# A change to a kernel

A Trainium2 kernel in raw Bass. Each change is traced through the code before it is run; then its result is given, and at the end why.

## The inputs

From the reference program:

~~~python
kernel_name = 'mk_recurrent_d2_jaxref_r8_4c1522'
~~~

The reference program's inputs, by name, type and shape:

~~~text
L0_attn_x: float32 [8, 512, 256]
L0_attn_Wq: float32 [256, 256]
L0_attn_Wk: float32 [64, 256]
L0_attn_Wv: float32 [64, 256]
L0_attn_Wo: float32 [256, 256]
L0_ffn_W1: float32 [1024, 256]
L0_ffn_W2: float32 [256, 1024]
L0_ffn_W3: float32 [1024, 256]
L1_attn_Wq: float32 [256, 256]
L1_attn_Wk: float32 [256, 256]
L1_attn_Wv: float32 [256, 256]
L1_attn_Wo: float32 [256, 256]
L1_attn_lambda_q1: float32 [8]
L1_attn_lambda_k1: float32 [8]
L1_attn_lambda_q2: float32 [8]
L1_attn_lambda_k2: float32 [8]
L1_attn_subln_weight: float32 [16]
L1_ffn_gate_w: float32 [8, 256]
L1_ffn_gate_bias: float32 [8]
L1_ffn_shared_gw: float32 [704, 256]
L1_ffn_shared_dw: float32 [256, 352]
L1_ffn_up_w: float32 [8, 352, 256]
L1_ffn_down_w: float32 [8, 256, 176]
~~~

## The kernel

This version passes the check below. Parts that the changes do not touch are left out, as marked.

~~~python
import math
from contextlib import ExitStack
import concourse.bass as bass
from concourse import mybir
F32 = mybir.dt.float32
F32R = mybir.dt.float32r
BF16 = mybir.dt.bfloat16
I32 = mybir.dt.int32
ALU = mybir.AluOpType
ACT = mybir.ActivationFunctionType
AX = mybir.AxisListType
P = 128
T = 512
NT = T // P
C = 256
KC = C // P
B = 8
G4 = 4
UNITS = (4, 8)
U0 = (0, UNITS[0])
U_ALL = sum(UNITS)
DH = (16, 8)
DV = 16
NV = (4, 16)
ROWS = (48, 32)
EXP_SCALE = (1.0 / math.sqrt(16), 1.0 / math.sqrt(8))
HT = (8, 14)
J_ALL = sum(HT)
SHARED_T = 3
NE = 8
EH = 176
EPS = 1e-5
LAMBDA_INIT = 0.8 - 0.6 * math.exp(-0.3 * 12)
BIG = 3.0e38
QK_MAX = 1.0e18
RSQRT_MAGIC = 1597463007.0
MROW = P - 1
PACKS = 11
SCORE_PACKS = [(0, g, 1) for g in (2, 3, 0, 1)] + [(1, g, 1) for g in (2, 3, 0, 1)] + [(2, 2, 2), (2, 0, 2), (3, 0, 4)]
BIAS_PACKS = {2: 1, 3: 2, 6: 3, 7: 4, 9: 5, 10: 6}
POOL_PACKS_TO = (2, 6, 9)
MAX_PACKS = [(3, g, 1) for g in range(4)] + [(2, g, 1) for g in range(4)] + [(1, 0, 2), (1, 2, 2), (0, 0, 4)]
PACKS_TO = (4, 8, 10, 11)
SLOPES = [float((2.0 ** -0.5) ** (h + 1)) for h in range(16)]
TILE_IN = {1: 2, 2: 4, 3: 6}
TILE_AFTER = {0: 1, 1: 3, 2: 5, 3: 7, 4: 14, 5: 15, 6: 16, 7: 17, 8: 18, 9: 19, 10: 20, 11: 21}
FRONT_TILES = (8, 9, 10, 11, 12, 13)
UP_SLOTS = 3
RINGS_AHEAD = (0, 1, 2)
UP_EARLY = 8
UP_INSIDE = 9
RMS_STEPS = 17
PROJ = [
# ... lines 54 to 56 left out
PASSES = ((0, 0), (0, 1), (1, 0))
UP_STEPS = KC * len(PASSES)
def layer_of(u):
    return 0 if u < UNITS[0] else 1
def q_slot(u):
    return (0, 1, 1, 0)[u] if u < UNITS[0] else u % 2
def k_slot(u):
    return u if u < UNITS[0] else u % 2
def q_rows(u):
    return 64 * (u // 2)
def last_of_layer(u):
    return u in (UNITS[0] - 1, U_ALL - 1)
def layer_tile(j):
    return (0, j) if j < HT[0] else (1, j - HT[0])
def gate_segments(n):
    r, out = P * n, []
    while r < P * n + P:
        e = r // EH
        m = min(EH * (e + 1), P * n + P) - r
        out.append((e, r - P * n, m))
        r += m
    return out
def gated_layers_kernel(nc, x_in, w0_qk, w0_v, w0_o, w_up, w0_down, w1_qk, w1_v, w1_o, w1_down,
                        w1_gate, gate_bias, lambdas, subln, c_ident, c_hadamard, c_dist, c_causal, out):
    with ExitStack() as ctx:
        def sb(name, shape, dt=F32):
            return ctx.enter_context(nc.sbuf_tensor(name, shape, dt))
        each_batch = {}
        batch = [0]
        def sem(name, each=0):
            s = ctx.enter_context(nc.semaphore(name))
            body_sems.append(s)
            each_batch[s.num] = each
            return s
        def so_far(s, n):
            return n + each_batch[s.num] * batch[0]
        def before(s, n):
            return n + each_batch[s.num] * (batch[0] - 1)
        def clear(sems):
            first, last = sems[0].num, sems[-1].num
            assert last - first + 1 == len(sems)
            nc.sync.sem_clear(range(first, last + 1))
        body_sems = []
        dram = lambda name, shape: nc.dram_tensor(name, shape, F32, kind="Internal").ap()
# ... lines 101 to 115 left out
        causal_bf = sb("causal_bf", [P, G4, P], BF16)
        mask_strip = sb("mask_strip", [P, T], BF16)
        dist = sb("dist", [P, T])
        minus_half = sb("minus_half", [P, 4])
# ... lines 120 to 149 left out
        bank = [ctx.enter_context(nc.psum_tensor(f"bank{i}", [P, 512], F32)) for i in range(8)]
        MX, SC, PV, MISC, FB = bank[0:2], bank[2:4], bank[4], bank[5], bank[6:8]
# ... lines 152 to 165 left out
        s_small = sem("constants_loaded")
        s_mask = sem("masks_ready")
        s_big = sem("other_weights_loaded")
        s_fw = sem("butterflies_done")
# ... lines 170 to 176 left out
        hadamard = tb[:, 0:P]
        causal_f = tb[:, P:2 * P]
        n_ustage = 4
        raw = [(slots[:, 0:2, :].rearrange("p a n -> p (a n)")[:, 0:640], wqk[0], w0_qk),
# ... lines 181 to 201 left out
        packs = (PACKS, PACKS * (U_ALL - 1))
        s_mp, s_mr, s_mT = two("max_scores_in_psum", packs), two("max_reduced", packs), two("max_transposed", turns)
        s_mc, s_mrow = two("max_copied", turns), two("max_row_loaded", (16, 16 * (U_ALL - 1)))
        s_ring = {u: sem(f"ring_of_unit_{u}_loaded", 32) for u in RINGS_AHEAD}
        s_ringn = [sem("ring_even_loaded", 16 * 5 * 4), sem("ring_odd_loaded", 16 * (2 + 5 * 4))]
# ... lines 207 to 240 left out
        def stage(i, part):
            return slots[:, 2 * i + part, :]
        def wait_images(eng, l, tiles):
            for i in range(tiles):
                eng.wait_ge(s_img[l][i], so_far(s_img[l][i], 32))
        def wait_images_before(eng):
            for s in s_img[0]:
                eng.wait_ge(s, before(s, 32))
        def mx(u):
            return (0, 0) if u == 0 else (1, u - 1)
        def third_apart(u):
            return UNITS[0] <= u < U_ALL - 1
        def probs_of(u, kt):
            if kt == 3:
                return probs[:, 1, :, 3 * P:T]
            if kt == 2 and third_apart(u):
                return xn[0][:]
            return probs[:, kt % 2, :, 0:T - P * kt]
        def readers_of_place(u, kt):
            if kt == 0:
                return 4 * (u - 1) + (1 if third_apart(u - 1) else 3)
            if kt == 2 and not third_apart(u):
                return 4 * u + 1
            return 4 * (u - 1) + kt + 1
        def wait_place(eng, u, kt):
            if readers_of_place(u, kt) > 0:
                eng.wait_ge(s_pv, so_far(s_pv, readers_of_place(u, kt)))
        def load_x(sp, t0):
            sp.dma_start(xin[:], x_in[t0, :].rearrange("(t p) c -> p t c", p=P)).then_inc(s_x, 16)
        def write_images(sp, l, tiles):
            for i in tiles:
                is_q, _, m, h0 = PROJ[l][i]
                d = DH[l]
                img = (q_img if is_q else k_img)[l][h0:h0 + m // d]
                sp.wait_ge(s_phi[l], so_far(s_phi[l], i + 1))
                high, low = (slice(0, 2), 2) if is_q else (slice(0, 3, 2), 1)
                rows = img.rearrange("h (d t) n -> (h d) t n", d=d)
                sp.dma_start(rows[:, high, :], stage(i, 0)[0:m, :].unsqueeze(1).to_broadcast([m, 2, T]))\
                    .then_inc(s_img[l][i], 16)
                sp.wait_ge(s_plo[l], so_far(s_plo[l], i + 1))
                sp.dma_start(rows[:, low, :], stage(i, 1)[0:m, :]).then_inc(s_img[l][i], 16)
        def ring_load(sp, u):
            l = layer_of(u)
            w = u - U0[l]
            s, ks = q_slot(u), k_slot(u)
# ... lines 286 to 299 left out
        def wait_ring(eng, u):
            if u == 0:
                eng.wait_ge(s_ring[0], so_far(s_ring[0], 32))
            elif u in RINGS_AHEAD:
                if batch[0]:
                    eng.wait_ge(s_ring[u], before(s_ring[u], 32))
            else:
                first = (4, 3)[u % 2]
                eng.wait_ge(s_ringn[u % 2], so_far(s_ringn[u % 2], 16 * sum(2 if layer_of(i) == 0 else 5 for i in range(first, u + 1, 2))))
        def max_row(sp, u):
            k, n = mx(u)
            sp.wait_ge(s_mc[k], so_far(s_mc[k], n + 1))
            sp.dma_start(qring[layer_of(u)][MROW:MROW + 1, q_slot(u), :, :].rearrange("a g (t n) -> a (g t) n", t=NT)
                         .bitcast(F32), mneg[:].bitcast(F32)).then_inc(s_mrow[k], 16)
        def up_load(sp, j, done=None):
            if j == UP_SLOTS and batch[0]:
                sp.wait_ge(s_ahead, before(s_ahead, 2))
            if j > UP_SLOTS:
                sp.wait_ge(s_u, so_far(s_u, j - UP_SLOTS))
            sp.dma_start(upring[:, j % UP_SLOTS].rearrange("p a h k n -> p (a h k n)").bitcast(F32), up_img[j])\
                .then_inc(done or s_up[j % UP_SLOTS], 16)
        def up_load_next(sp, j):
            if j == 0:
                sp.wait_ge(s_u, so_far(s_u, J_ALL - 1))
            sp.dma_start(upring[:, j].rearrange("p a h k n -> p (a h k n)").bitcast(F32), up_img[j]).then_inc(s_uppre[j], 16)
        def product(out_ap, a, b, part_a, part_b, first=0, count=KC * len(PASSES)):
            steps = [(k, pa, pb) for k in range(KC) for pa, pb in PASSES]
            for n in range(first, first + count):
                k, pa, pb = steps[n]
                last = nc.tensor.matmul(out_ap, part_a(a, pa, k), part_b(b, pb, k), start=(n == 0),
                                        stop=(n == len(steps) - 1))
            return last
        def pe_turn(pe, l, half):
            pe.wait_ge(s_xn[l], so_far(s_xn[l], half + 1))
            if half:
                pe.wait_ge(s_xnlo[l], so_far(s_xnlo[l], KC))
            for k in range(KC):
                for tt in (2 * half, 2 * half + 1):
                    last = nc.tensor.transpose(MX[k][:, tt * P:(tt + 1) * P], xn[l][:, tt, k * P:(k + 1) * P], ident[:])
            last.then_inc(s_xnTp[l], 1)
        def token_half(half):
            return slice(0, T) if half is None else slice(half * T // 2, (half + 1) * T // 2)
        def pe_project(pe, l, i, half=None):
            _, c0, m, _ = PROJ[l][i]
            cols = token_half(half)
            if l == 0 and i == 2:
                pe.wait_ge(s_pc[0], so_far(s_pc[0], 1))
            bk = [[MX[0], MX[1], MX[0]], [SC[0], SC[1], MX[0], MX[1]]][l][i]
            last = product(bk[0:m, cols], wqk[l], xnT[l], lambda w, p, k: w[:, p, k, c0:c0 + m],
                           lambda t, p, k: t[:, p, k, cols])
            if half != 0:
                last.then_inc(s_proj[l], 1)
        def pe_v(pe, l, tts=range(NT)):
            w = DV * NV[l]
            if l == 0:
                pe.wait_ge(s_pc[0], so_far(s_pc[0], 2))
            for tt in tts:
                o = MX[1][:, tt * w:(tt + 1) * w] if l == 0 else (PV, MISC)[tt // 2][:, (tt % 2) * w:(tt % 2 + 1) * w]
                last = product(o, xnT[l], wv[l], lambda t, p, k: t[:, p, k, tt * P:(tt + 1) * P],
                               lambda w_, p, k: w_[:, p, k, :])
            if tt == NT - 1:
                last.then_inc(s_vp[l], 1)
        def pe_max_pack(pe, u, i):
            l, s, ks = layer_of(u), q_slot(u), k_slot(u)
            k, done = mx(u)
            n = PACKS * done + i
            qt, g0, heads = MAX_PACKS[i]
            w = P * (qt + 1)
            if n >= 2:
                pe.wait_ge(s_mr[k], so_far(s_mr[k], n - 1))
            bk = MX[n % 2]
            for g in range(g0, g0 + heads):
                last = nc.tensor.matmul(bk[:, (g - g0) * w:(g - g0 + 1) * w], qring[l][0:MROW, s, g, qt * P:(qt + 1) * P],
                                        kring[l][0:MROW, ks, 0:w], start=True, stop=True)
            if l == 1 and heads == 1:
                last.then_inc(s_mp[k], 1)
                return
            diag = bk[:, 0:heads * w].rearrange("p (g n) -> p g n", g=heads)[:, :, qt * P:w]
            nc.tensor.matmul(diag, ident_bf[:], causal_bf[:, 0:heads, :], start=False, stop=True,
                             skip_group_check=True).then_inc(s_mp[k], 1)
        def pe_max_turn(pe, u):
            k, n = mx(u)
            pe.wait_ge(s_mr[k], so_far(s_mr[k], PACKS * (n + 1)))
            nc.tensor.transpose(MX[n % 2][0:G4 * NT, 0:P], nmax[:, u % 2].rearrange("p g t -> p (g t)"), ident[:])\
                .then_inc(s_mT[k], 1)
        def pe_score_pack(pe, u, i):
            l, s, ks = layer_of(u), q_slot(u), k_slot(u)
            n = PACKS * u + i
            kt, g0, heads = SCORE_PACKS[i]
            w = T - P * kt
            if n >= 2:
                of, j = divmod(n - 2, PACKS)
                if layer_of(of) == 0 and j in BIAS_PACKS:
                    pe.wait_ge(s_bs, so_far(s_bs, len(BIAS_PACKS) * of + BIAS_PACKS[j]))
                else:
                    pe.wait_ge(s_exp, so_far(s_exp, n - 1))
            if i == 0 and u:
                pe.wait_ge(s_mrow[1], so_far(s_mrow[1], 16 * u))
            if n < 2 and batch[0]:
                if i == 0:
                    pe.wait_ge(s_mrow[0], before(s_mrow[0], 16))
                pe.wait_ge(s_gx, before(s_gx, 4))
            nc.tensor.matmul(SC[n % 2][:, 0:heads * w].rearrange("p (g n) -> p g n", g=heads),
                             kring[l][:, ks, kt * P:(kt + 1) * P],
                             qring[l][:, s, g0:g0 + heads, kt * P:T], start=True, stop=True).then_inc(s_sc, 1)
        def pe_pv(pe, u, kt):
            l = layer_of(u)
            if l == 0:
                pe.wait_ge(s_exp, so_far(s_exp, PACKS * u + PACKS_TO[kt]))
                if kt < NT - 1:
                    pe.wait_ge(s_pm2, so_far(s_pm2, 3 * u + kt + 1))
            else:
                pe.wait_ge(s_pm, so_far(s_pm, 4 * (u - U0[1]) + kt + 1))
            if kt == 0 and u:
                pe.wait_ge(s_ot, so_far(s_ot, u))
            for g in range(G4):
                hv = u if l == 0 else 2 * (u - U0[1]) + g // 2
                last = nc.tensor.matmul(PV[32 * g:32 * g + DV + 1, kt * P:T], v[l][:, kt, hv, :],
                                        probs_of(u, kt)[:, g, :], start=(kt == 0),
                                        stop=(kt == NT - 1), skip_group_check=True)
            last.then_inc(s_pv, 1)
        def pe_out_turn(pe, u):
            pe.wait_ge(s_ot, so_far(s_ot, u + 1))
            if u:
                pe.wait_ge(s_on, so_far(s_on, u))
            for tt in range(NT):
                last = nc.tensor.transpose(MISC[:, tt * P:(tt + 1) * P], ot[:, tt * P:(tt + 1) * P], ident[:])
            last.then_inc(s_oTp, 1)
        def pe_up(pe, j, half, first=0, count=UP_STEPS, tokens=None):
            l, _ = layer_tile(j)
            cols = token_half(tokens)
            if first == 0 and tokens != 1:
                pe.wait_ge((s_gu, s_h)[half], so_far((s_gu, s_h)[half], j))
                if j == HT[0]:
                    pe.wait_ge(s_fo, so_far(s_fo, half + 1))
                if half == 0 and j >= UP_SLOTS:
                    pe.wait_ge(s_up[j % UP_SLOTS], so_far(s_up[j % UP_SLOTS], 16 * (j // UP_SLOTS)))
                elif half == 0 and batch[0]:
                    pe.wait_ge(s_uppre[j], before(s_uppre[j], 16))
            last = product(FB[half][:, cols], upring, xnT[l], lambda w, p, k: w[:, j % UP_SLOTS, p, half, k, :],
                           lambda t, p, k: t[:, p, k, cols], first, count)
            if first + count == UP_STEPS and tokens != 0:
                last.then_inc((s_g, s_u)[half], 1)
        def pe_up_ahead(pe, half, first=0, count=UP_STEPS):
            last = product(FB[half][:], upring, xnT[0], lambda w, p, k: w[:, 0, p, half, k, :],
                           lambda t, p, k: t[:, p, k, :], first, count)
            if first + count == UP_STEPS:
                last.then_inc(s_ahead, 1)
        def pe_up_between(pe, j, i, halves=2, packs=PACKS):
            for n in range(UP_STEPS * halves * i // packs, UP_STEPS * halves * (i + 1) // packs):
                pe_up(pe, j + n // (2 * UP_STEPS), n // UP_STEPS % 2, n % UP_STEPS, 1)
        def pe_router(pe, tts):
            for tt in tts:
                last = product(MX[1][:, tt * NE:(tt + 1) * NE], xnT[1], wgate,
                               lambda t, p, k: t[:, p, k, tt * P:(tt + 1) * P], lambda w, p, k: w[:, p, k, :])
            if tt == NT - 1:
                last.then_inc(s_rp, 1)
        def pe_down(pe, l, tt, part=None):
            js = range(HT[l]) if part is None else part
            for j in js:
                if tt == 0 and j == 0:
                    pe.wait_ge(s_gu, so_far(s_gu, (HT[0], J_ALL)[l]))
                    pe.wait_ge(s_h, so_far(s_h, (HT[0], J_ALL)[l] - 1))
                    if l == 1:
                        pe.wait_ge(s_hw, so_far(s_hw, HT[1] - SHARED_T - 1))
                if tt == 0 and j == HT[l] - 1:
                    pe.wait_ge(s_h, so_far(s_h, (HT[0], J_ALL)[l]))
                    if l == 1:
                        pe.wait_ge(s_hw, so_far(s_hw, HT[1] - SHARED_T))
                last = nc.tensor.matmul(FB[tt // 2][:, (tt % 2) * C:(tt % 2 + 1) * C], hbuf[:, j, tt * P:(tt + 1) * P],
                                        wdown[l][:, j, :], start=(j == 0), stop=(j == HT[l] - 1))
            if tt % 2 and js[-1] == HT[l] - 1:
                last.then_inc(s_dn, 1)
        def pe_o_turn(pe, l):
            pe.wait_ge(s_on, so_far(s_on, (UNITS[0], U_ALL)[l]))
            if l == 1:
                pe.wait_ge(s_rm, so_far(s_rm, RMS_STEPS))
            for k in range(KC):
                for tt in range(NT):
                    last = nc.tensor.transpose((PV, MISC)[k][:, tt * P:(tt + 1) * P], o_sb[l][:, tt, k * P:(k + 1) * P],
                                               ident[:])
                last.then_inc(s_oTt, 1)
        def pe_attention_out(pe, l, half):
            pe.wait_ge(s_oTs, so_far(s_oTs, 2 * (l + 1)))
            for tt in (2 * half, 2 * half + 1):
                for k in range(KC):
                    last = nc.tensor.matmul(SC[half][:, (tt % 2) * C:(tt % 2 + 1) * C], oT[:, k, tt * P:(tt + 1) * P],
                                            wo[l][:, k, :], start=(k == 0), stop=(k == KC - 1))
            last.then_inc(s_so, 1)
        def act_turn(act, l, half):
            for k in range(KC):
                act.wait_ge(s_xnTp[l], so_far(s_xnTp[l], half + 1))
                nc.scalar.copy(xnT[l][:, 0, k, half * 256:half * 256 + 256],
                               MX[k][:, half * 256:half * 256 + 256]).then_inc(s_xnhi[l], 1)
        def act_project(act, l, i):
            m = PROJ[l][i][2]
            act.wait_ge(s_pc[l], so_far(s_pc[l], i + 1))
            nc.scalar.copy(stage(i, 0)[0:m, :].bitcast(F32R), stage(i, 1)[0:m, :]).then_inc(s_phi[l], 1)
        def act_v(act, l):
            act.wait_ge(s_vp[l], so_far(s_vp[l], 1))
            if l == 0:
                last = nc.scalar.copy(v[0][:, :, :, 0:DV], MX[1][:, 0:256].rearrange("p (t h d) -> p t h d", t=NT, h=4))
            else:
                for i in range(2):
                    last = nc.scalar.copy(v[1][:, 2 * i:2 * i + 2, :, 0:DV],
                                          (PV, MISC)[i][:].rearrange("p (t h d) -> p t h d", t=2, h=16))
            last.then_inc(s_v[l], 1)
        def act_strips(act, u):
            for g in (2, 3):
                last = nc.scalar.activation(estrip[:, u % 2, g - 2, :], dist[:], ACT.Exp, scale=-SLOPES[4 * u + g])
            last.then_inc(s_es if u else s_es0, 1)
        def act_max_copy(act, u):
            k, n = mx(u)
            act.wait_ge(s_mT[k], so_far(s_mT[k], n + 1))
            if n:
                act.wait_ge(s_mrow[1], so_far(s_mrow[1], 16 * n))
            elif k and batch[0]:
                act.wait_ge(s_mrow[0], before(s_mrow[0], 16))
            nc.scalar.activation(mneg[:], MX[n % 2][0:G4 * NT, 0:P], ACT.Copy,
                                 scale=(1.0, -1.0)[layer_of(u)]).then_inc(s_mc[k], 1)
        def act_exps(act, u, i):
            n = PACKS * u + i
            kt, g0, heads = SCORE_PACKS[i]
            w = T - P * kt
            pr = probs_of(u, kt)[:, g0:g0 + heads, :]
            scores = SC[n % 2][:, 0:heads * w].rearrange("p (g n) -> p g n", g=heads)
            scale = EXP_SCALE[layer_of(u)]
            biased = layer_of(u) == 0 and i in BIAS_PACKS
            if not biased:
                act.wait_ge(s_sc, so_far(s_sc, n + 1))
                wait_place(act, u, kt)
            if u == U0[1] and i == 0:
                wait_images(act, 1, 4)
            if u == 0 and i == 0 and batch[0]:
                wait_images_before(act)
            if biased:
                act.wait_ge(s_bs, so_far(s_bs, len(BIAS_PACKS) * u + BIAS_PACKS[i]))
            nc.scalar.activation(pr, pr if biased else scores, ACT.Exp, scale=scale).then_inc(s_exp, 1)
        def act_tanh(act, j):
            if j:
                act.wait_ge(s_g, so_far(s_g, j))
                act.wait_ge(s_gu, so_far(s_gu, j))
            elif batch[0]:
                act.wait_ge(s_ahead, before(s_ahead, 1))
            if j == HT[0]:
                act.wait_ge(s_fo, so_far(s_fo, 2))
            nc.scalar.activation(tb[:], FB[0][:], ACT.Tanh, scale=0.5).then_inc(s_t, 1)
        def act_tanh_down(act, l, half):
            act.wait_ge(s_dn, so_far(s_dn, 2 * l + half + 1))
            act.wait_ge(s_gu, so_far(s_gu, (HT[0], J_ALL)[l]))
            if half:
                act.wait_ge(s_fo, so_far(s_fo, 2 * l + half))
            nc.scalar.activation(tb[:], FB[half][:], ACT.Tanh, scale=0.5).then_inc(s_t, 1)
        def act_pv_copy(act, u):
            act.wait_ge(s_pv, so_far(s_pv, 4 * (u + 1)))
            if u:
                act.wait_ge(s_oTp, so_far(s_oTp, u))
            nc.scalar.copy(ot[:], PV[:]).then_inc(s_ot, 1)
        def act_o_turn(act, l):
            for k in range(KC):
                act.wait_ge(s_oTt, so_far(s_oTt, 2 * l + k + 1))
                nc.scalar.copy(oT[:, k, :], (PV, MISC)[k][:]).then_inc(s_oTs, 1)
        def dve_norm(dve, l, half):
            dve_stats(dve, l, half)
            dve_apply(dve, l, half)
        def dve_stats(dve, l, half):
            src = (xin, x)[l]
            for tt in (2 * half, 2 * half + 1):
                nc.vector.bn_stats(stats[:, tt, :], src[:, tt, :]).then_inc(s_stat[l], 1)
            dve.wait_ge(s_stat[l], so_far(s_stat[l], 2 * half + 2))
            for tt in (2 * half, 2 * half + 1):
                nc.vector.bn_aggr(mv[:, tt, :], stats[:, tt, :]).then_inc(s_aggr[l], 1)
        def dve_apply(dve, l, half):
            src = (xin, x)[l]
            dve.wait_ge(s_rstd[l], so_far(s_rstd[l], half + 1))
            for tt in (2 * half, 2 * half + 1):
                last = nc.vector.tensor_scalar(xn[l][:, tt, :], src[:, tt, :], mv[:, tt, 0:1], rstd[:, tt:tt + 1],
                                               ALU.subtract, ALU.mult)
            last.then_inc(s_xn[l], 1)
        def pool_norm(pool, l, half):
            tts = slice(2 * half, 2 * half + 2)
            pool.wait_ge(s_aggr[l], so_far(s_aggr[l], 2 * half + 2))
            nc.gpsimd.tensor_scalar(rstd[:, tts], mv[:, tts, 1], EPS, None, ALU.add).then_inc(s_veps[l], 1)
            pool.wait_ge(s_veps[l], so_far(s_veps[l], half + 1))
            nc.gpsimd.tensor_tensor(rstd[:, tts], rstd[:, tts], minus_half[:, 0:2], ALU.pow).then_inc(s_rstd[l], 1)
        def dve_turn(dve, l, half):
            for k in range(KC):
                dve.wait_ge(s_xnhi[l], so_far(s_xnhi[l], 2 * half + k + 1))
                cols = slice(half * 256, half * 256 + 256)
                nc.vector.tensor_tensor(xnT[l][:, 1, k, cols], MX[k][:, cols], xnT[l][:, 0, k, cols].bitcast(F32),
                                        ALU.subtract).then_inc(s_xnlo[l], 1)
        def dve_project(dve, l, i):
            m = PROJ[l][i][2]
            bk = [[MX[0], MX[1], MX[0]], [SC[0], SC[1], MX[0], MX[1]]][l][i]
            dve.wait_ge(s_proj[l], so_far(s_proj[l], i + 1))
            if l == 1:
                nc.vector.tensor_scalar(stage(i, 1)[0:m, :], bk[0:m, :], QK_MAX, -QK_MAX, ALU.min,
                                        ALU.max).then_inc(s_pc[1], 1)
            else:
                nc.vector.tensor_copy(stage(i, 1)[0:m, :], bk[0:m, :]).then_inc(s_pc[0], 1)
        def project_low(engine, eng, l, i):
            m = PROJ[l][i][2]
            eng.wait_ge(s_phi[l], so_far(s_phi[l], i + 1))
            engine.tensor_tensor(stage(i, 1)[0:m, :].bitcast(F32R), stage(i, 1)[0:m, :], stage(i, 0)[0:m, :],
                                 ALU.subtract).then_inc(s_plo[l], 1)
        def dve_maxima(dve, u, i):
            qt, g0, heads = MAX_PACKS[i]
            w = P * (qt + 1)
            k, done = mx(u)
            n = PACKS * done + i
            dve.wait_ge(s_mp[k], so_far(s_mp[k], n + 1))
            if i == 0 and done >= 2:
                dve.wait_ge(s_mT[1], so_far(s_mT[1], done - 1))
            if i == 0 and k == 1 and done < 2 and batch[0]:
                turned = (s_mT[1], s_mT[0])[done]
                dve.wait_ge(turned, before(turned, turns[1 - done]))
            l = layer_of(u)
            if l == 1 and heads == 1:
                scores = MX[n % 2][:, 0:w]
                nc.vector.tensor_tensor_reduce(scores, scores, mask_strip[:, T - w:T], 1.0, -BIG, ALU.add, ALU.max,
                                               nmax[:, u % 2, g0, qt:qt + 1]).then_inc(s_mr[k], 1)
                return
            nc.vector.tensor_reduce(nmax[:, u % 2, g0:g0 + heads, qt],
                                    MX[n % 2][:, 0:heads * w].rearrange("p (g n) -> p g n", g=heads),
                                    AX.X, ALU.max, negate=(l == 0)).then_inc(s_mr[k], 1)
        def dve_bias(dve, u, i):
            n = PACKS * u + i
            kt, g0, _ = SCORE_PACKS[i]
            w = T - P * kt
            dve.wait_ge(s_sc, so_far(s_sc, n + 1))
            if n == min(BIAS_PACKS) and batch[0]:
                wait_images_before(dve)
            wait_place(dve, u, kt)
            heads = ((0, 1), range(G4))[kt // 3] if kt > 1 else (g0,)
            for g in heads:
                last = nc.vector.scalar_tensor_tensor(probs_of(u, kt)[:, g, :], dist[:, 0:w],
                                                      -SLOPES[4 * u + g] / EXP_SCALE[0],
                                                      SC[n % 2][:, (g - g0) * w:(g - g0 + 1) * w], ALU.mult, ALU.add)
            last.then_inc(s_bs, 1)
        def pool_distances(pool, u, kt):
            w = T - P * kt
            pool.wait_ge(s_exp, so_far(s_exp, PACKS * u + POOL_PACKS_TO[kt]))
            if u:
                pool.wait_ge(s_es, so_far(s_es, u))
            elif batch[0]:
                pool.wait_ge(s_es0, before(s_es0, 1))
            pr = probs_of(u, kt)[:, 2:4, :]
            nc.gpsimd.affine_select(pr[:, :, 0:P], pr[:, :, 0:P], [[0, 2], [1, P]], ALU.is_ge, 0.0, base=0,
                                    channel_multiplier=-1).then_inc(s_pc2, 1)
            pool.wait_ge(s_pc2, so_far(s_pc2, 3 * u + kt + 1))
            nc.gpsimd.tensor_tensor(pr[:, :, 0:w], pr[:, :, 0:w], estrip[:, u % 2, :, 0:w], ALU.mult).then_inc(s_pm2, 1)
        def dve_gate_half(dve, j):
            dve.wait_ge(s_t, so_far(s_t, j + 1 + (2 if j >= HT[0] else 0)))
            nc.vector.scalar_tensor_tensor(hbuf[:, layer_tile(j)[1], :], tb[:], 1.0, FB[0][:], ALU.add,
                                           ALU.mult).then_inc(s_gu, 1)
        def dve_linear_half(dve, j):
            if j:
                dve.wait_ge(s_u, so_far(s_u, j))
            elif batch[0]:
                dve.wait_ge(s_ahead, before(s_ahead, 2))
            dve.wait_ge(s_gu, so_far(s_gu, j + 1))
            h = hbuf[:, layer_tile(j)[1], :]
            nc.vector.scalar_tensor_tensor(h, h, 0.5, FB[1][:], ALU.mult, ALU.mult).then_inc(s_h, 1)
        def dve_down_half(dve, l, half):
            dve.wait_ge(s_t, so_far(s_t, (HT[0], J_ALL + 2)[l] + half + 1))
            nc.vector.scalar_tensor_tensor(fo[:, 2 * half:2 * half + 2, :].rearrange("p t c -> p (t c)"), tb[:], 1.0,
                                           FB[half][:], ALU.add, ALU.mult).then_inc(s_fo, 1)
        def dve_normalise(dve, u):
            l = layer_of(u)
            dve.wait_ge(s_oTp, so_far(s_oTp, u + 1))
            m = MISC[:].rearrange("p (a c) -> p a c", c=32)
            if u:
                dve.wait_ge(s_on, so_far(s_on, u))
            nc.vector.reciprocal(rden[:], m[:, :, DV]).then_inc(s_rd, 1)
            dve.wait_ge(s_rd, so_far(s_rd, u + 1))
            if l == 0:
                o = o_sb[0][:, :, 64 * u:64 * u + 64].rearrange("p t (g d) -> p t g d", g=G4)
            else:
                w = u - U0[1]
                o = on[:, :, 4 * w:4 * w + 4, :]
            nc.vector.tensor_tensor(
                o, MISC[:].rearrange("p (t g c) -> p t g c", t=NT, g=G4)[:, :, :, 0:DV],
                rden[:].rearrange("p (t g) -> p t g", t=NT).unsqueeze(3).to_broadcast([P, NT, G4, DV]),
                ALU.mult).then_inc(s_on, 1)
        def dve_router(dve):
            sc, scb, top, two_, w, rep = (rt[:, i] for i in range(6))
            dve.wait_ge(s_rsg, so_far(s_rsg, 1))
            nc.vector.tensor_scalar(sc, sc, 1.0, 0.5, ALU.add, ALU.mult).then_inc(s_rtk, 1)
            dve.wait_ge(s_rtk, so_far(s_rtk, 1))
            nc.vector.tensor_tensor(scb, sc, bias_e[:].unsqueeze(1).to_broadcast([P, NT, NE]), ALU.add).then_inc(s_rtk, 1)
            dve.wait_ge(s_rtk, so_far(s_rtk, 2))
            for tt in range(NT):
                last = nc.vector.max(top[:, tt, :], scb[:, tt, :])
            last.then_inc(s_rtk, 1)
            dve.wait_ge(s_rtk, so_far(s_rtk, 3))
            nc.vector.tensor_copy(two_[:, :, 0:2], top[:, :, 0:2]).then_inc(s_rtk, 1)
            dve.wait_ge(s_rtk, so_far(s_rtk, 4))
            for tt in range(NT):
                last = nc.vector.match_replace(rep[:, tt, :], two_[:, tt, :], scb[:, tt, :], -BIG)
# ... lines 699 to 701 left out
            dve.wait_ge(s_rtk, so_far(s_rtk, 6))
            nc.vector.tensor_reduce(rs[:], w, AX.X, ALU.add).then_inc(s_rtk, 1)
            dve.wait_ge(s_rtk, so_far(s_rtk, 7))
            nc.vector.reciprocal(rs[:], rs[:]).then_inc(s_rtk, 1)
            dve.wait_ge(s_rtk, so_far(s_rtk, 8))
            nc.vector.tensor_tensor(w, w, rs[:].unsqueeze(2).to_broadcast([P, NT, NE]), ALU.mult).then_inc(s_rtk, 1)
        def dve_rms(dve, more_batches=True):
# ... lines 709 to 713 left out
            def step(instruction):
                nonlocal n
                n += 1
                instruction.then_inc(s_rm, 1)
                dve.wait_ge(s_rm, so_far(s_rm, n))
# ... lines 719 to 722 left out
            step(nc.vector.tensor_tensor(sq, o3, o3, ALU.mult))
            step(nc.vector.tensor_reduce(ms, sq, AX.X, ALU.add))
            step(nc.vector.tensor_scalar(ms, ms, 1.0 / DV, EPS, ALU.mult, ALU.add))
            step(nc.vector.tensor_scalar(sh.bitcast(I32), ms.bitcast(I32), 1, None, ALU.arith_shift_right))
# ... lines 727 to 734 left out
        def dve_update_x(dve, l, half):
            dve.wait_ge(s_so, so_far(s_so, 2 * l + half + 1))
            dve.wait_ge(s_fo, so_far(s_fo, 2 * l + half + 1))
            tts = slice(2 * half, 2 * half + 2)
            f = fo[:, tts, :].rearrange("p t c -> p (t c)")
            nc.vector.scalar_tensor_tensor(f, SC[half][:], 0.5, f, ALU.mult, ALU.mult).then_inc(s_gx, 1)
            dve.wait_ge(s_gx, so_far(s_gx, 2 * l + half + 1))
            if l == 0 and half == 0 and batch[0]:
                dve.wait_ge(s_out, before(s_out, 32))
            nc.vector.tensor_tensor(x[:, tts, :], (xin, x)[l][:, tts, :], fo[:, tts, :], ALU.add).then_inc(s_xr, 1)
            dve.wait_ge(s_xr, so_far(s_xr, 2 * l + half + 1))
        def act_up_high(act, t):
            s = t % n_ustage
            act.wait_ge(s_uin[s], so_far(s_uin[s], 16 * (t // n_ustage + 1)))
            nc.scalar.copy(hbuf[:, 2 * s, :].bitcast(F32R), hbuf[:, 2 * s + 1, :]).then_inc(s_uhi, 1)
        def dve_up_low(dve, t):
            s = t % n_ustage
            dve.wait_ge(s_uhi, so_far(s_uhi, t + 1))
            nc.vector.tensor_tensor(hbuf[:, 2 * s + 1, :].bitcast(F32R), hbuf[:, 2 * s + 1, :], hbuf[:, 2 * s, :],
                                    ALU.subtract).then_inc(s_ulo, 1)
        with nc.Block() as block:
            @block.sync
            def _(sp):
                load_x(sp, slice(0, T))
                small = ((ident[:], c_ident), (hadamard, c_hadamard), (causal_f, c_causal), (dist[:], c_dist),
                         (bias_e[:], gate_bias.partition_broadcast(P)),
                         (lam_in[:].rearrange("p a b -> p (a b)"), lambdas.partition_broadcast(P)),
# ... lines 762 to 817 left out
            def _(pe):
                pe.wait_ge(s_small, so_far(s_small, 16 * 7))
                for half in (0, 1):
                    pe_turn(pe, 0, half)
                pe.wait_ge(s_xnlo[0], so_far(s_xnlo[0], 2 * KC))
                pe.wait_ge(s_rlo, so_far(s_rlo, len(raw)))
                for i in range(3):
                    pe_project(pe, 0, i)
                pe_v(pe, 0)
                wait_ring(pe, 0)
                pe.wait_ge(s_v[0], so_far(s_v[0], 1))
                pe.wait_ge(s_mask, so_far(s_mask, 2))
                for i in range(PACKS):
                    pe_max_pack(pe, 0, i)
                pe_max_turn(pe, 0)
                pe.wait_ge(s_uppre[0], so_far(s_uppre[0], 16))
                for half in (0, 1):
                    pe_up_ahead(pe, half)
                nc.tensor.matmul(PV[:], zero_t[:, 0, 0:P], zero_t[:, 0, :], start=True, stop=True)
                pe.wait_ge(s_fw, so_far(s_fw, 14))
                for t in range(HT[0]):
                    if t >= 2:
                        pe.wait_ge(s_hade, so_far(s_hade, t - 1))
                    nc.tensor.matmul(SC[t % 2][:, 0:C], hadamard, tmp8[:, t, :], start=True, stop=True).then_inc(s_had, 1)
            @block.scalar
            def _(act):
                act.wait_ge(s_raw, so_far(s_raw, 16 * len(raw)))
                for stage_, w, _ in raw:
                    nc.scalar.copy(w[:, 0].rearrange("p k n -> p (k n)"), stage_).then_inc(s_rhi, 1)
                act_turn(act, 0, 0)
                act_up_high(act, 0)
                act_turn(act, 0, 1)
                act_up_high(act, 1)
                for i in range(3):
                    act_project(act, 0, i)
                    act_up_high(act, 2 + i)
                act.wait_ge(s_v0, so_far(s_v0, 1))
                act_v(act, 0)
                act_strips(act, 0)
                for t in range(5, UP_EARLY):
                    act_up_high(act, t)
                act_max_copy(act, 0)
                for t in range(UP_EARLY, J_ALL):
                    act_up_high(act, t)
                    if t == UP_EARLY + 2:
                        act.wait_ge(s_lam, so_far(s_lam, 3))
                        nc.scalar.activation(lam[:, 2:4], lam[:, 0:2], ACT.Exp).then_inc(s_lamx, 1)
                for t in range(HT[0]):
                    act.wait_ge(s_had, so_far(s_had, t + 1))
                    nc.scalar.copy(wdown[0][:, t, :], SC[t % 2][:, 0:C]).then_inc(s_hade, 1)
            @block.vector
            def _(dve):
                nc.vector.memset(zero_t, 0.0)
                nc.vector.memset(ones_row, 1.0)
                nc.vector.memset(minus_half[:], -0.5).then_inc(s_zero, 1)
                nc.vector.memset(v[0][:].rearrange("p t h d -> p (t h d)"), 1.0).then_inc(s_v0, 1)
                dve.wait_ge(s_x, so_far(s_x, 16))
                for half in (0, 1):
                    dve_norm(dve, 0, half)
                dve.wait_ge(s_raw, so_far(s_raw, 16 * len(raw)))
                for i, (stage_, w, _) in enumerate(raw):
                    dve.wait_ge(s_rhi, so_far(s_rhi, i + 1))
                    nc.vector.tensor_tensor(w[:, 1].rearrange("p k n -> p (k n)"), stage_,
                                            w[:, 0].rearrange("p k n -> p (k n)").bitcast(F32),
                                            ALU.subtract).then_inc(s_rlo, 1)
                dve_turn(dve, 0, 0)
                dve_up_low(dve, 0)
                dve_turn(dve, 0, 1)
                dve_up_low(dve, 1)
                for i in range(3):
                    dve_project(dve, 0, i)
                    project_low(nc.vector, dve, 0, i)
                    dve_up_low(dve, 2 + i)
                dve.wait_ge(s_small, so_far(s_small, 16 * 7))
                nc.vector.tensor_copy(ident_bf[:], ident[:]).then_inc(s_mask, 1)
                nc.vector.tensor_copy(causal_bf[:], causal_f.unsqueeze(1).to_broadcast([P, G4, P])).then_inc(s_mask, 1)
                nc.vector.memset(mask_strip[:, 0:T - P], 0.0)
                nc.vector.tensor_copy(mask_strip[:, T - P:T], causal_f)
                for i in range(PACKS):
                    dve_maxima(dve, 0, i)
                    if i % 3 == 2:
                        dve_up_low(dve, 5 + i // 3)
                for t in range(UP_EARLY, J_ALL):
                    dve_up_low(dve, t)
                    if t == UP_EARLY:
                        for i in (0, 1):
                            nc.vector.tensor_tensor(lam_in[:, 2 * i, :], lam_in[:, 2 * i, :], lam_in[:, 2 * i + 1, :],
                                                    ALU.mult).then_inc(s_lam, 1)
                        dve.wait_ge(s_lam, so_far(s_lam, 2))
                        nc.vector.tensor_reduce(lam[:, 0:2], lam_in[:, 0:4:2, :], AX.X, ALU.add).then_inc(s_lam, 1)
                    if t == UP_EARLY + 3:
                        dve.wait_ge(s_wd, so_far(s_wd, 16))
                        src, dst = wdown[0][:], tmp8
                        n = 0
                        for b in (1, 2, 4):
                            for i in range(0, HT[0], 2 * b):
                                lo, hi = slice(i, i + b), slice(i + b, i + 2 * b)
                                nc.vector.tensor_tensor(dst[:, lo, :], src[:, lo, :], src[:, hi, :],
                                                        ALU.add).then_inc(s_fw, 1)
                                nc.vector.tensor_tensor(dst[:, hi, :], src[:, lo, :], src[:, hi, :],
                                                        ALU.subtract).then_inc(s_fw, 1)
                                n += 2
                            dve.wait_ge(s_fw, so_far(s_fw, n))
                            src, dst = dst, src
                    if t == UP_EARLY + 6:
                        nc.vector.memset(qring[1][:].rearrange("p a g n -> p (a g n)").bitcast(F32), 0.0)
                    if t == UP_EARLY + 9:
                        nc.vector.memset(v[1][:].rearrange("p t h d -> p (t h d)"), 1.0)
                        nc.vector.memset(rt[:].rearrange("p a t e -> p (a t e)"), BIG)
                dve.wait_ge(s_lamx, so_far(s_lamx, 1))
                nc.vector.tensor_tensor(lam[:, 4:5], lam[:, 3:4], lam[:, 2:3], ALU.subtract).then_inc(s_lam, 1)
                dve.wait_ge(s_lam, so_far(s_lam, 4))
                nc.vector.tensor_scalar(lam[:, 5:6], lam[:, 4:5], -LAMBDA_INIT, None, ALU.add)
                nc.vector.tensor_scalar(gln[:], gln[:], 1.0 - LAMBDA_INIT, None, ALU.mult)
        nc.gpsimd.dma_reset()
        nc.all_engine_barrier()
        clear(setup_sems + body_sems)
        nc.all_engine_barrier()
        with nc.Block() as block:
            def sp_batch(sp, b, more_batches):
                def rest_of_unit(u):
                    j = TILE_AFTER[u]
                    if j + 2 < J_ALL:
                        up_load(sp, j + 2)
                    if not last_of_layer(u) and not last_of_layer(u + 1):
                        sp.wait_ge(s_sc, so_far(s_sc, PACKS * (u + 1)))
                        ring_load(sp, u + 2)
                    if not last_of_layer(u):
                        max_row(sp, u + 1)
                up_load(sp, UP_SLOTS)
                loads_after_row = {1: (4,), 2: (5, 6), 3: (7, 8)}
                for u in range(1, UNITS[0]):
                    max_row(sp, u)
                    sp.wait_ge(s_mrow[1], so_far(s_mrow[1], 16 * u))
                    if u == 1:
                        ring_load(sp, UNITS[0] - 1)
                    for j in loads_after_row[u]:
                        up_load(sp, j)
                up_load(sp, FRONT_TILES[0] + 1)
                up_load(sp, FRONT_TILES[0] + 2)
                write_images(sp, 1, (0, 1))
                ring_load(sp, UNITS[0])
                write_images(sp, 1, (2, 3))
                ring_load(sp, UNITS[0] + 1)
                max_row(sp, UNITS[0])
                if more_batches:
                    load_x(sp, slice((b + 1) * T, (b + 2) * T))
                for u in range(UNITS[0], U_ALL):
                    rest_of_unit(u)
                if more_batches:
                    write_images(sp, 0, (0, 1))
                    ring_load(sp, 0)
# ... lines 970 to 982 left out
            def _(sp):
                for b in range(B):
                    batch[0] = b
                    sp_batch(sp, b, b + 1 < B)
                sp.wait_ge(s_out, so_far(s_out, 32))
            def pe_batch(pe, b, more_batches):
                def unit(u):
# ... lines 990 to 994 left out
                    for i in range(PACKS):
# ... lines 996 to 1006 left out
                        if i == 3 and u not in U0 and not at_end:
                            pe_out_turn(pe, u - 1)
                        if i == (7, 5)[layer_of(u)] and not at_end:
                            pe_pv(pe, u, 0)
                        if u == U_ALL - 1 and i in (5, 8) and more_batches:
# ... lines 1012 to 1123 left out
            def _(pe):
                for b in range(B):
                    batch[0] = b
                    pe_batch(pe, b, b + 1 < B)
            def act_batch(act, b, more_batches):
# ... lines 1129 to 1165 left out
                nc.scalar.activation(rt[:, 0].rearrange("p t e -> p (t e)"), MX[1][:, 0:NT * NE], ACT.Tanh,
                                     scale=0.5).then_inc(s_rsg, 1)
                act_v(act, 1)
                act_tanh(act, FRONT_TILES[0])
# ... lines 1170 to 1201 left out
            def _(act):
                for b in range(B):
                    batch[0] = b
                    act_batch(act, b, b + 1 < B)
            def dve_batch(dve, b, more_batches):
                def unit(u):
                    more = not last_of_layer(u)
                    late = layer_of(u) == 0
                    for i in range(PACKS):
                        if late and i in BIAS_PACKS and i < PACKS - 1:
# ... lines 1212 to 1302 left out
            def _(dve):
                for b in range(B):
                    batch[0] = b
                    dve_batch(dve, b, b + 1 < B)
            def weigh(pool, j):
                n = j - HT[0] - SHARED_T
                if n < 0:
                    return
                pool.wait_ge(s_h, so_far(s_h, j + 1))
                pool.wait_ge(s_gr[n % 2], so_far(s_gr[n % 2], 16 * sum(len(gate_segments(m)) for m in range(n % 2, n + 1, 2))))
                h = hbuf[:, j - HT[0], :]
                nc.gpsimd.tensor_tensor(h, h, gring[:, n % 2, :], ALU.mult).then_inc(s_hw, 1)
            def gate_load(pool, j):
                n = j - HT[0] - SHARED_T
                if n < 0 or j >= J_ALL:
                    return
                if n >= 2:
                    pool.wait_ge(s_hw, so_far(s_hw, n - 1))
                for e, r, m in gate_segments(n):
                    nc.gpsimd.dma_start(gring[r:r + m, n % 2, :],
                                        gate_img[e].partition_broadcast(m)).then_inc(s_gr[n % 2], 16)
# ... lines 1324 to 1362 left out
            def _(pool):
                for b in range(B):
                    batch[0] = b
                    pool_batch(pool, b, b + 1 < B)
# ... lines 1367 to 1370 left out
def kernel(**inputs):
# ... lines 1372 to 1375 left out
    def chunks(w):
        return np.ascontiguousarray(w.T.reshape(KC, P, -1).transpose(1, 0, 2))
    def up_tiles(gate, lin):
        both = np.stack([gate, lin]).reshape(2, -1, P, KC, P)
        return both.transpose(1, 4, 0, 3, 2).reshape(-1, P, 2 * KC * P)
    def down_tiles(w):
        return np.ascontiguousarray(w.T.reshape(-1, P, C).transpose(1, 0, 2))
# ... lines 1383 to 1416 left out
    args = [nc.dram_tensor("in_" + n, v.shape, mybir.dt.from_np(v.dtype), kind="ExternalInput").ap()
            for n, v in arrays.items()]
    out = nc.dram_tensor("out", (B * T, C), F32, kind="ExternalOutput").ap()
# ... lines 1420 to 1423 left out
~~~

## The check

Each version is built for the chip and then run in the instruction-level simulator with its race detector on. The run must end, and the outputs must be finite and agree with the reference within bounds. A version can fail by a data race, a semaphore race, a deadlock, NaN or inf, wrong values, a read of memory that it has not written, or a refusal by the build. The simulator fills memory that was never written with NaN and refuses most reads of bytes that still belong to an earlier tile.

## Change 1, to the kernel above

~~~diff
--- before.py
+++ after.py
@@ -371,7 +371,7 @@
             for g in range(g0, g0 + heads):
                 last = nc.tensor.matmul(bk[:, (g - g0) * w:(g - g0 + 1) * w], qring[l][0:MROW, s, g, qt * P:(qt + 1) * P],
                                         kring[l][0:MROW, ks, 0:w], start=True, stop=True)
-            if l == 1 and heads == 1:
+            if heads == 1:
                 last.then_inc(s_mp[k], 1)
                 return
             diag = bk[:, 0:heads * w].rearrange("p (g n) -> p g n", g=heads)[:, :, qt * P:w]
@@ -516,7 +516,7 @@
             elif k and batch[0]:
                 act.wait_ge(s_mrow[0], before(s_mrow[0], 16))
             nc.scalar.activation(mneg[:], MX[n % 2][0:G4 * NT, 0:P], ACT.Copy,
-                                 scale=(1.0, -1.0)[layer_of(u)]).then_inc(s_mc[k], 1)
+                                 scale=-1.0).then_inc(s_mc[k], 1)
         def act_exps(act, u, i):
             n = PACKS * u + i
             kt, g0, heads = SCORE_PACKS[i]
@@ -613,15 +613,14 @@
             if i == 0 and k == 1 and done < 2 and batch[0]:
                 turned = (s_mT[1], s_mT[0])[done]
                 dve.wait_ge(turned, before(turned, turns[1 - done]))
-            l = layer_of(u)
-            if l == 1 and heads == 1:
+            if heads == 1:
                 scores = MX[n % 2][:, 0:w]
                 nc.vector.tensor_tensor_reduce(scores, scores, mask_strip[:, T - w:T], 1.0, -BIG, ALU.add, ALU.max,
                                                nmax[:, u % 2, g0, qt:qt + 1]).then_inc(s_mr[k], 1)
                 return
             nc.vector.tensor_reduce(nmax[:, u % 2, g0:g0 + heads, qt],
                                     MX[n % 2][:, 0:heads * w].rearrange("p (g n) -> p g n", g=heads),
-                                    AX.X, ALU.max, negate=(l == 0)).then_inc(s_mr[k], 1)
+                                    AX.X, ALU.max).then_inc(s_mr[k], 1)
         def dve_bias(dve, u, i):
             n = PACKS * u + i
             kt, g0, _ = SCORE_PACKS[i]
~~~

### Trace

1. The hunks in order.
   - `pe_max_pack`: the early return now covers layer 0 packs with `heads == 1`, so the causal matmul (`ident_bf`, `causal_bf`) is skipped there. This touches `MX` banks 0 and 1 and `s_mp`.
   - `act_max_copy`: the scale becomes -1.0 for both layers. This touches `mneg` and `s_mc`.
   - `dve_maxima`: layer 0 packs with one head take `tensor_tensor_reduce` with `mask_strip`; the others lose `negate`. This touches `MX`, `mask_strip`, `nmax` and `s_mr`.

2. Semaphore counts on PE. For one head in layer 0, the single matmul carries `last.then_inc(s_mp[k], 1)` and returns. Before the change, the causal matmul carried the one increment. Pack 0 of unit 0 still gives 1, pack 5 gives 6 and pack 10 gives 11. DVE waits `n + 1`, and each of its branches gives one `s_mr`. For unit 3, `mx(3)` is (1, 2), so pack 0 has n = 22 and waits for 23. Counts are unchanged.

3. Is the layer 0 sign still consistent? Old: `negate=True` stored -max and the copy scaled by 1.0. New: both branches store +max and the copy scales by -1.0. The row in `qring[0]` at `MROW` holds -max either way. Packs 8, 9 and 10 have 2, 2 and 4 heads, still get `diag` from PE, and now also store +max. All sixteen columns of `nmax` share one sign. Closed by `scale=-1.0`.

4. Does the mask cover the right columns?
   - Pack 0 is (3, 0, 1): w = 512, slice `mask_strip[:, 0:512]`, with zeros in 0..383 and causal in 384..511, the diagonal tile of qt = 3.
   - Pack 4 is (2, 0, 1): w = 384, slice 128:512, causal in the tile's last 128 columns.
   
   Both agree with `diag`'s `qt * P:w`. The output `nmax[:, u % 2, g0, qt:qt + 1]` is [128, 1], one slot. Values close.

5. Operand legality. One tensor input is fp32 PSUM, the other is bf16 SBUF, so the limit of one PSUM tensor input per VectorE instruction holds. The PSUM write is fp32. The in-place write is bounded by `s_mr`: PE waits `n - 1` before pack n, which covers pack n - 2 in the same bank, and `pe_max_turn` waits all 11. The bank hazard closes.

6. Who writes `mask_strip` before its first read? The only printed writers are in the setup vector block:
   `nc.vector.memset(mask_strip[:, 0:T - P], 0.0)` and
   `nc.vector.tensor_copy(mask_strip[:, T - P:T], causal_f)`.
   Neither has a `then_inc`. The next lines are `for i in range(PACKS): dve_maxima(dve, 0, i)`. Before the change, unit 0 used `tensor_reduce`, which never read the strip. The first reader was unit 4 in the body block, behind `nc.all_engine_barrier()`. Now the first reader is pack 0 of unit 0, in this same block.

7. Could the wait in `dve_maxima` order it? For i = 0 it is `dve.wait_ge(s_mp[0], 1)`, as `mx(0)` is (0, 0). `batch[0]` is 0 and k is 0, so no further wait applies. PE raises `s_mp[0]` after `pe.wait_ge(s_mask, 2)`. Those two increments come from the `ident_bf` and `causal_bf` copies, both issued before the strip writes. PE's other waits, `s_v[0]` and the unit 0 ring, lead back to projections earlier still. Nothing in that chain starts from the strip's memset or copy, so the round trip through PE proves only that `causal_bf` is finished.

8. Does the Vector queue itself order write and read? It issues in order, but the Trainium skill's VectorE page says the DRAIN between ops does not make a same-engine read-after-write safe, and that a `tensor_copy` of the tail of a just-written tile measured stale. The copy of `causal_f` is directly in front of the `tensor_tensor_reduce`, with only a sequencer wait between. The read spans columns 0..511, overlapping both writes. The kernel guards such pairs elsewhere, as with `s_rd` before `rden` is used and `s_gx` before `fo` is read. No such pair guards this one.

9. Remaining places. A middle pack in setup, pack 4, also reads columns 128..511. By then no increment made after the strip writes has been waited for until `s_mr` of pack 0 passes through PE, which is too late for pack 0. In the body, units 1 to 3 read the strip behind the barrier, so they are ordered. `act_max_copy` still waits `s_mT` and keeps its `mneg` guards. Parts of `pe_batch` and `dve_batch` are left out; the finding does not rest on them.

10. Weighing. Counts, signs, mask columns and bank hand-offs hold. The one fault is the unordered write then read of `mask_strip` on VectorE in setup. It is in program order on every schedule and met at the first max pack. Values may well come out right in a simulated run, so the race detector is what should report it. The forecast is a data race.

Verdict before the run: it fails with a data race (chance of passing: 8 in 100).

### Result

The version failed with a data race.

~~~text
RaceCondition: Single-core race (core 0)
READ(mask_strip) without proper synchronization with prior op WRITE(mask_strip) which is DVE instruction #39, but this READ is only synchronized with DVE instructions through #38.
Prior Instruction I-527 : DVE Memset out=[dt.uint32@mask_strip_set:[[256, 128], [1, 192]]] mode=Const constant=0 
Current Instruction I-530 : DVE TENSOR_TENSOR_REDUCE_ADD_MAX wait:S[max_scores_in_psum_0]>=1 out=[dt.float32@bank0_set:[[512, 128], [1, 512]], dt.float32@nmax_set+3:[[32, 128], [1, 1]]] in=[dt.float32@bank0_set:[[512, 128], [1, 512]], dt.bfloat16@mask_strip_set:[[512, 128], [1, 512]], -300000000000000000000000000000000000000, 1] isa_opcode=174 verify=True op_name=TENSOR_TENSOR_REDUCE_ADD_MAX rd1_en=True subdim=0 shape=CustomDveShape.TTSS imm2=0.0 row=1 perf_max=0 stateful=False 
~~~

## Trying a fix

Steps 6 to 8 found this: DVE #39 (I-527) is the strip's memset, #38 the `causal_bf` copy. Pack 0's read, I-530, is covered only through #38, via `max_scores_in_psum_0`. Both strip writes must precede the last `s_mask` increment; its existing path through PE then covers them.

~~~diff
--- before.py
+++ after.py
@@ -889,8 +889,8 @@
                     dve_up_low(dve, 2 + i)
                 dve.wait_ge(s_small, so_far(s_small, 16 * 7))
+                nc.vector.memset(mask_strip[:, 0:T - P], 0.0)
+                nc.vector.tensor_copy(mask_strip[:, T - P:T], causal_f)
                 nc.vector.tensor_copy(ident_bf[:], ident[:]).then_inc(s_mask, 1)
                 nc.vector.tensor_copy(causal_bf[:], causal_f.unsqueeze(1).to_broadcast([P, G4, P])).then_inc(s_mask, 1)
-                nc.vector.memset(mask_strip[:, 0:T - P], 0.0)
-                nc.vector.tensor_copy(mask_strip[:, T - P:T], causal_f)
                 for i in range(PACKS):
                     dve_maxima(dve, 0, i)
~~~

PE waits for `s_mask` at 2 before the matmul that raises `s_mp[0]`, so pack 0's wait now covers both strip writes as well as the two mask copies. `causal_f` is still read behind `s_small`. No count, tile or wait changes, so no new deadlock is expected. The remaining risk is a later fault in the layer 0 maxima or in left-out body code, which the first race hid; signs and mask columns hold on paper. Chance of passing: 92 in 100.

The patched version passed the check.

The run confirms that the new order is accepted and that no second fault shows; the patched version was not run on a chip. The patch cures the fault and keeps the whole change. "Both strip writes must precede the last `s_mask` increment" is too strong: increments on the strip writes with a Vector wait for them would also order the read. Given up is the overlap of PE's first max pack with the strip writes.

## Why change 1 failed

The deciding rule is in the message, and the Trainium skill's VectorE page agrees: a same-engine read-after-write needs ordering, and the DRAIN does not give it. Before the change, the `l == 1` test kept setup's maxima off the strip. A chip is exposed too, chiefly at the copied tail directly before the reader; the delay of the `s_mp` wait may hide it; not run.

The trace in hindsight. The forecast was right. Step 7 decided it: it followed `s_mp[0]` back through PE to `s_mask` 2 and found nothing that starts from the strip's writes. The message confirms that chain, and the patched version uses the same chain as its cure.

The patched version's pass settles the doubts of steps 2 to 5 on counts, sign and mask columns, as far as the simulator checks them.

To carry over. When a change gives a buffer an earlier first reader, look for a wait, at that reader or earlier on its engine, that leads back to an increment on the buffer's last write or, where that write is compute, on a later compute instruction of the same engine (or, within one engine, for an explicit drain between the two), even when writer and reader share the Vector queue; a semaphore raised for neighbouring writes just before does not cover it.
